# A change to a kernel

A Trainium2 kernel in raw Bass. Each change is traced through the code before it is run; then its result is given, and at the end why.

## The inputs

The reference program's inputs, by name, type and shape:

~~~text
L0_attn_x: float32 [4, 1024, 512]
L0_attn_Wqkv: float32 [512, 1536]
L0_attn_bqkv: float32 [1536]
L0_attn_Wo: float32 [512, 512]
L0_attn_bo: float32 [512]
L0_ffn_router_weight: float32 [16, 512]
L0_ffn_e_bias: float32 [16]
L0_ffn_w_up: float32 [16, 512, 256]
L0_ffn_w_down: float32 [16, 256, 512]
L0_ffn_shared_up: float32 [512, 1024]
L0_ffn_shared_down: float32 [1024, 512]
L0_c: float32 [4, 512]
L0_wmod: float32 [512, 3072]
~~~

## The kernel

This version passes the check below. Parts that the changes do not touch are left out, as marked.

~~~python
import concourse.bass as bass
from concourse import mybir
from contextlib import ExitStack
P = 128
D = 512
KC = D // P
H, DH = 16, 32
NB, S = 4, 1024
T = NB * S
NT = S // P
SCALE = float(DH) ** -0.5
MASKED = -10000.0 / SCALE
NEG = -1e30
EPS = 1e-5
PRIMED = 1
SA, CA1, GA, SB, CB1, GB, GABO = range(7)
def setup_phase(nc, K):
    f32 = mybir.dt.float32
    ALU, ACT = mybir.AluOpType, mybir.ActivationFunctionType
    ctx = ExitStack()
    with ctx:
        sb = lambda n, s, d=f32: ctx.enter_context(nc.sbuf_tensor(n, s, d))
# ... lines 23 to 36 left out
        pm = [ctx.enter_context(nc.psum_tensor(f"pmod{i}", [P, 512], f32)) for i in range(7)]
# ... lines 38 to 42 left out
        block = ctx.enter_context(nc.Block())
        @block.sync
        def _(sp):
# ... lines 46 to 51 left out
            sp.dma_start(bo4[:, :], K.bo.rearrange("(a n) -> a n", a=1).broadcast_to([NB, D])).then_inc(w_in, 16)
# ... lines 53 to 59 left out
        def _(pool):
# ... lines 61 to 67 left out
            nc.gpsimd.affine_select(out=K.ident[:, :], in_=K.ident[:, :], compare_op=ALU.not_equal, fill=1.0, base=0,
                                    pattern=[[-1, P]], channel_multiplier=1).then_inc(consts, 1)
            nc.gpsimd.affine_select(out=K.mask[:, 512 - P:512], in_=K.mask[:, 512 - P:512], compare_op=ALU.is_ge, fill=NEG, base=0,
# ... lines 71 to 83 left out
        def _(dve):
# ... lines 85 to 90 left out
            nc.vector.tensor_tensor(silu[:, :, :], cT[:, :, :], sig[:, :, :], ALU.mult).then_inc(silu_done, 1)
# ... lines 92 to 97 left out
            for i, src in ((0, 2), (1, 5)):
                dve.wait_ge(mag_done, i + 1)
                nc.vector.tensor_scalar(sgn[:, i, :], pm[src][0:NB, :], 0.0, 0.5, ALU.is_ge, ALU.subtract).then_inc(step, 1)
            dve.wait_ge(step, 6)
            for i, kind in ((0, GA), (1, GB)):
                nc.vector.scalar_tensor_tensor(modr[:, kind, :], mag[:, i, :], 0.5, sgn[:, i, :], ALU.max, ALU.mult)\
# ... lines 104 to 108 left out
            nc.vector.tensor_tensor(modr[:, GABO, :], modr[:, GA, :], bo4[:, :], ALU.mult).then_inc(step, 1)
            for k in range(KC):
                dve.wait_ge(hi_done, k + 1)
                nc.vector.tensor_tensor(K.wlo[:, k, :], wraw[:, k, :], K.whi[:, k, :].bitcast(f32), ALU.subtract)
# ... lines 113 to 133 left out
def attention_phase(nc, K):
    f32, f32r = mybir.dt.float32, mybir.dt.float32r
    ALU, ACT, AX = mybir.AluOpType, mybir.ActivationFunctionType, mybir.AxisListType
    NPAIR = H // 2
# ... lines 138 to 171 left out
    TOTAL = {k: ring.count(k) for k in set(ring)}
    assert len(ring) % 3 == 0, len(ring)
    ctx = ExitStack()
    with ctx:
        sb = lambda n, s, d=f32: ctx.enter_context(nc.sbuf_tensor(n, s, d))
        sem = lambda n: ctx.enter_context(nc.semaphore(n))
# ... lines 178 to 182 left out
        with nc.sbuf_tensor("xt", [P, NT, D], f32) as xt:
# ... lines 184 to 198 left out
        pb = lambda n, s: ctx.enter_context(nc.psum_tensor(n, s, f32))
# ... lines 200 to 231 left out
        block = ctx.enter_context(nc.Block())
        @block.sync
        def _(sp):
            with sp.Fori(0, NB) as b:
                for p in range(NPAIR):
                    if p >= NSLOT:
                        sp.wait_ge(sc_done, b * (NPAIR * NST) + NST * (p - NSLOT + 1))
                        apart(sp)
# ... lines 240 to 249 left out
                sp.dma_start(ga_bc[:, :], K.modd[bass.ds(b, 1), GA, :].broadcast_to([P, D])).then_inc(mod2_in, 16)
                sp.dma_start(gabo_bc[:, :], K.modd[bass.ds(b, 1), GABO, :].broadcast_to([P, D])).then_inc(mod2_in, 16)
                for j in range(NT):
                    if j >= 2:
                        sp.wait_ge(x1_ready, b * NT + j - 1 + PRIMED)
                    sp.dma_start(xr[:, j % 2, :], K.x[bass.ds(b * S + OUT[j] * P, P), :]).then_inc(xr_in[j % 2], 16)
                    if j >= 1:
                        sp.wait_ge(x1_ready, b * NT + j + PRIMED)
                        sp.dma_start(K.x1d[bass.ds(b * S + OUT[j - 1] * P, P), :], u[:, (j - 1) % 2, :]).then_inc(x1_out[(j - 1) % 2], 16)
                sp.wait_ge(x1_ready, b * NT + NT + PRIMED)
                sp.dma_start(K.x1d[bass.ds(b * S + OUT[NT - 1] * P, P), :], u[:, (NT - 1) % 2, :]).then_inc(x1_out[(NT - 1) % 2], 16)
# ... lines 261 to 263 left out
        def _(pool):
            def ln_rstd(f, j):
                pool.wait_ge(mv_ready, f * NT + j + 1)
                apart(pool)
# ... lines 268 to 270 left out
            def upper_off(b, p, s):
# ... lines 272 to 275 left out
                apart(pool)
                t = pr[:, g % PRB, :, off:off + P]
                nc.gpsimd.affine_select(out=t, in_=t, compare_op=ALU.is_ge, fill=0.0, base=0,
                                        pattern=[[0, 2], [1, P]], channel_multiplier=-1).then_inc(tri_done, 1)
            def normalise(b, n):
# ... lines 281 to 283 left out
                nc.gpsimd.tensor_tensor(t, t, oD[:, c, :], ALU.mult).then_inc(o_norm, 1)
# ... lines 285 to 310 left out
        def _(act):
# ... lines 312 to 328 left out
            def mt_evac(b, p):
                for z, c in enumerate(CHUNKS):
                    if z == 0 and p >= NSLOT:
                        act.wait_ge(sc_done, b * NPAIR * NST + NST * (p - NSLOT + 1))
                        apart(act)
# ... lines 334 to 356 left out
            def load_rows(f):
                with nc.allow_non_contiguous_dma(reason="512 numbers by partition"):
                    for i, kind in ((0, SA), (1, CA1)):
                        for k in range(KC):
                            act.dma_start(mod_t[:, i, k:k + 1], K.modd[bass.ds(f, 1), kind, k * P:(k + 1) * P].rearrange("a p -> p a"))\
                                .then_inc(mod_in, 16)
                for i in range(NT // 2):
                    act.dma_start(xt[:, 2 * i:2 * i + 2, :], K.x[bass.ds(f * S + i * 2 * P, 2 * P), :].rearrange("(j p) d -> p j d", p=P))\
# ... lines 365 to 404 left out
        def _(dve):
            def ln_stats(b, j):
# ... lines 407 to 412 left out
                apart(dve)
                nc.vector.bn_aggr(mv[:, j % 2, :], stats[:, j % 2, :]).then_inc(mv_ready, 1)
            def ln_norm(b, j):
                dve.wait_ge(rstd_ready, b * NT + j + 1)
                nc.vector.tensor_scalar(xt[:, j, :], xt[:, j, :], mv[:, j % 2, 0:1], rstd[:, j % 2, 1:2],
                                        ALU.subtract, ALU.mult).then_inc(xn_ready, 1)
            def split(f, j):
# ... lines 420 to 422 left out
                nc.vector.tensor_tensor(hlo[:, j, :, :], h[:, j % 2, :, :], hhi[:, :, j * P:(j + 1) * P].bitcast(f32),
                                        ALU.subtract).then_inc(hlo_ready, 1)
            def p_low(b, hg, some):
                for n in some:
# ... lines 427 to 429 left out
                    nc.vector.scalar_tensor_tensor(st[:, 2 * which + 1, c * CH:(c + 1) * CH], bank[:, :],
                                                   K.bias[:, which * KC + hg:which * KC + hg + 1],
                                                   st[:, 2 * which, c * CH:(c + 1) * CH].bitcast(f32),
                                                   ALU.add, ALU.subtract).then_inc(p_lo, 1)
            def m_reduce(b, p, n):
# ... lines 435 to 437 left out
                if k0 <= qt * P < k0 + w:
                    apart(dve)
# ... lines 440 to 444 left out
                else:
                    nc.vector.tensor_reduce(mx[:, heads[0]:heads[-1] + 1, qt, part],
                                            bank[:, 0:len(heads) * w].rearrange("p (e k) -> p e k", e=len(heads)),
                                            AX.X, ALU.max).then_inc(m_red, 1)
            def m_rows(b, p):
                base = b * NPAIR * 3 + p * 3
                dve.wait_ge(m_red, b * NPAIR * NM + (p + 1) * NM)
                nc.vector.tensor_tensor(mx[:, :, 4:NT, 0], mx[:, :, 4:NT, 0], mx[:, :, 4:NT, 1], ALU.max).then_inc(mstep, 1)
                dve.wait_ge(mstep, base + 1)
                nc.vector.tensor_scalar(negm[:, :, :], mx[:, :, :, 0].rearrange("p e t -> p t e"), MASKED, -1.0, ALU.max, ALU.mult)\
                    .then_inc(mstep, 1)
                dve.wait_ge(mstep, base + 2)
                nc.vector.tensor_copy(mhi[:, :, :], negm[:, :, :]).then_inc(mstep, 1)
                dve.wait_ge(mstep, base + 3)
                dve.wait_ge(mt_done, b * 16 + 2 * p + PRIMED)
                nc.vector.tensor_copy(S_t[:, :, 0::32], mhi[:, :, :].bitcast(f32))
                nc.vector.tensor_tensor(S_t[:, :, 1::32], negm[:, :, :], mhi[:, :, :].bitcast(f32), ALU.subtract).then_inc(s_ready, 1)
# ... lines 462 to 476 left out
            def batch(b, more):
# ... lines 478 to 499 left out
                for j in range(NT):
# ... lines 501 to 503 left out
                    nc.vector.tensor_tensor(u[:, j % 2, :], bank[:, :], ga_bc[:, :], ALU.mult).then_inc(u_ready, 1)
# ... lines 505 to 513 left out
        def _(pe):
            def bank_for(b, kind, n, more=True):
# ... lines 516 to 519 left out
                else:
# ... lines 521 to 524 left out
                    done = b * TOTAL[before] + positions[before].index(old) + 1
                    if before == "hT":
                        pe.wait_ge(h_ready, done + NT)
                    elif before == "w":
                        pe.wait_ge(u_ready, done + PRIMED)
                    else:
                        pe.wait_ge(freed[before], done)
# ... lines 532 to 565 left out
            def m_transpose(b, p):
                for z, c in enumerate(CHUNKS):
                    bank = bank_for(b, "mt", 2 * p + z)
                    pe.wait_ge(s_ready, b * NPAIR + p + 1)
                    apart(pe)
# ... lines 571 to 649 left out
def apart(eng):
    eng.nop(nofuse=True)
class Kept:
    pass
def program_a(nc, K, ctx):
    f32, f32r, bf16 = mybir.dt.float32, mybir.dt.float32r, mybir.dt.bfloat16
    sb = lambda n, s, d=f32: ctx.enter_context(nc.sbuf_tensor(n, s, d))
    K.ident = sb("ident", [P, P])
    K.expo = sb("expo", [P, 4])
    a = ExitStack()
    with a:
        sb = lambda n, s, d=f32: a.enter_context(nc.sbuf_tensor(n, s, d))
        K.whi = sb("whi", [P, KC, 3 * D], f32r)
        K.wlo = sb("wlo", [P, KC, 3 * D], f32r)
        K.wo = sb("wo_sb", [P, KC, D])
        K.bias = sb("bias", [P, 3 * KC])
        K.mask = sb("mask", [P, 512])
        K.V = sb("V", [P, NT * D + DH])
        K.S = sb("S", [P, NT, 64])
        K.stk = sb("stk", [P, NSLOT, 2, 2, S], f32r)
        with nc.sbuf_tensor("ones_row", [P, S // 4], f32) as K.ones_row:
            setup_phase(nc, K)
        attention_phase(nc, K)
E = 16
# ... lines 674 to 676 left out
EI = 256
EC = EI // P
CH = 512
TPC = CH // P
NCH = T // CH
T_FROM = FC - TPC
NTILE = T // P
REGION = T + P
NET = (2 * T + E * (P - 1)) // P
DUMMY = E * REGION
ROWS = DUMMY + P
AHEAD = 3
XR = 4
WR = 8
RAW = 3
WX = KC * EI
WN = WX + EC * D
SLOT = 2 * WX
assert WX == EC * D
def fetch_weights(nc, K, e):
    z = e % RAW
    nc.gpsimd.dma_start(K.raw[:, z, 0:WX].rearrange("p (k n) -> p k n", k=KC),
# ... lines 699 to 714 stand in the diff
    nc.gpsimd.tensor_tensor(dn[:, :, 1, :], K.raw[:, z, WX:WN].rearrange("p (k n) -> p k n", k=EC),
                            dn[:, :, 0, :].bitcast(mybir.dt.float32), mybir.AluOpType.subtract).then_inc(K.w_ready, 1)
def shared_phase(nc, K):
    f32, f32r, bf16, u32 = mybir.dt.float32, mybir.dt.float32r, mybir.dt.bfloat16, mybir.dt.uint32
    ALU, ACT, AX = mybir.AluOpType, mybir.ActivationFunctionType, mybir.AxisListType
    ctx = ExitStack()
    with ctx:
        sb = lambda n, s, d=f32: ctx.enter_context(nc.sbuf_tensor(n, s, d))
        pb = lambda n, s: ctx.enter_context(nc.psum_tensor(n, s, f32))
        sem = lambda n: ctx.enter_context(nc.semaphore(n))
        xb, h2 = [None, None], [None, None]
        for par in range(2):
            xb[par], h2[par] = sb(f"xb{par}", [P, TPC, D]), sb(f"h2_{par}", [P, TPC, D])
        ahi = sb("ahi", [P, FC, CH], f32r)
        alo = sb("alo", [P, FC, CH], f32r)
        dn_own = sb("dn_own", [P, FC - 2, D])
        turned = sb("turned", [P, 2, 2, KC, CH], f32r)
        thi, tlo = turned[:, :, 0, :, :], turned[:, :, 1, :, :]
        bc = sb("bc", [P, 2, 3, D])
        stats = sb("stats2", [P, TPC, 6])
        mv = sb("mv2", [P, TPC, 2])
# ... lines 736 to 757 left out
        upb = [pb(f"up{i}", [P, CH]) for i in range(2)]
        dnb = [pb(f"dn{i}", [P, D]) for i in range(2)]
        xb_in = [sem(f"xb_in{i}") for i in range(2)]
        bc_in = [sem(f"bc_in{i}") for i in range(2)]
        bn, mv_ready, var_eps, rstd_ready = sem("bn2"), sem("mv2_ready"), sem("var_eps2"), sem("rstd2_ready")
        h2_scaled, h2_ready = sem("h2_scaled"), sem("h2_ready")
        t_done, thi_ready, tlo_ready = sem("t2_done"), sem("thi_ready"), sem("tlo_ready")
        r_done, s_ready, step = sem("r_done"), sem("sig_ready"), sem("route_step")
        chosen_ready, place_done, slots_ready = sem("chosen_ready"), sem("place_done"), sem("slots_ready")
        sent = [sem(f"sent{i}") for i in range(2)]
        up_done, relu_ready, sq_ready, ahi_ready, alo_ready = (sem(n) for n in
            ("up_done", "relu_ready", "sq_ready", "ahi_ready", "alo_ready"))
        dn_done, y_scaled, y_ready = sem("dn_done"), sem("y_scaled"), sem("y_ready")
        y_out = [sem(f"y_out{i}") for i in range(2)]
        K.rwhi = sb("rwhi", [P, KC, E], f32r)
        K.rwlo = sb("rwlo", [P, KC, E], f32r)
        K.ebias = sb("ebias", [P, E])
        K.order = sb("order", [P, E])
        K.region = sb("region", [P, E])
        K.gtri = sb("gtri", [P, NG, NG])
        K.tri = sb("tri", [P, P], bf16)
        K.ones = sb("ones", [P, P], bf16)
        kf, jf, ef = sb("kf", [P, NTILE]), sb("jf", [P, 1]), sb("ef", [P, E])
        k_i, j_i, e_i = (sq[:, 0, at:at + n].bitcast(mybir.dt.int32) for at, n in ((0, NTILE), (NTILE, 1), (2 * NTILE, E)))
        scratch = bc[:, 0, :, :].rearrange("p a d -> p (a d)")
# ... lines 783 to 790 stand in the diff
                  (slice(2, 4), h2[1][:, :, :].rearrange("p j d -> p (j d)").rearrange("p (k n) -> p k n", k=2))]
        dn_raw = [(slice(0, FC - 2), dn_own[:, :, :]), (slice(FC - 2, FC), y[:, :, :])]
        raw_in, rw_in, hi_done, lo_done, rw_t, rw_split = (sem(n) for n in
            ("c_raw_in", "rw_in", "c_hi_done", "c_lo_done", "rw_t", "rw_split"))
        dn_in, dn_hi, dn_lo, rw_hi, zero_out, zeroed, consts = (sem(n) for n in ("dn_in", "dn_hi", "dn_lo", "rw_hi", "zero_out", "c_zeroed", "c_consts"))
        lg_copied, lt_done = sem("lg_copied"), sem("lt_done")
        iotas, table_step, pads_known, padded = sem("iotas"), sem("table_step"), sem("pads_known"), sem("padded")
        in_columns, in_rows = sem("in_columns"), sem("in_rows")
        block = ctx.enter_context(nc.Block())
        def rounds(first, loop, chunk):
            first()
            with loop as i:
                chunk(2 * i, 0, i)
                chunk(2 * i + 1, 1, i + 1)
            chunk(NCH - 2, 0, NB - 1)
            chunk(NCH - 1, 1, None)
        @block.sync
        def _(sp):
            def load_tile(r, par, j):
                sp.dma_start(xb[par][:, j, :], K.x1d[bass.ds(r * CH + j * P, P), :]).then_inc(xb_in[par], 16)
            def load_rows(b, par):
                sp.dma_start(bc[:, par, :, :], K.modd[bass.ds(b, 1), SB:GB + 1, :].broadcast_to([P, 3, D])).then_inc(bc_in[par], 16)
            def first():
                sp.dma_start(rw_raw, K.rw).then_inc(rw_in, 16)
                sp.dma_start(K.ebias[:, :], K.eb.rearrange("(a n) -> a n", a=1).broadcast_to([P, E])).then_inc(rw_in, 16)
# ... lines 816 to 828 left out
            def chunk(q, par, b):
                more = not isinstance(q, int)
                if not more and q == NCH - 1:
                    sp.wait_ge(pads_known, 1)
                    for e in range(E):
                        row = sp.value_load(K.padi[0:1, e:e + 1], min_val=e * REGION, max_val=e * REGION + T)
                        sp.dma_start(K.xs[bass.ds(row, P), :], zero[:, :]).then_inc(padded, 16)
                for j in range(TPC):
                    sp.wait_ge(y_ready, q * TPC + j + 1 + PRIMED)
                    sp.dma_start(K.part[bass.ds(q * CH + j * P, P), :], y[:, j % 2, :]).then_inc(y_out[j % 2], 16)
# ... lines 839 to 850 left out
        def _(pool):
            def inverse_deviation(r):
                pool.wait_ge(mv_ready, r * TPC + TPC)
                apart(pool)
                nc.gpsimd.tensor_scalar(rstd[:, 0, :], mv[:, :, 1], EPS, None, ALU.add).then_inc(var_eps, 1)
                pool.wait_ge(var_eps, r + 1)
                nc.gpsimd.tensor_tensor(rstd[:, 1, :], rstd[:, 0, :], K.expo[:, 0:TPC], ALU.pow).then_inc(rstd_ready, 1)
            def low(q, m):
                pool.wait_ge(ahi_ready, q * FC + m + 1)
                nc.gpsimd.tensor_tensor(alo[:, m, :], sq[:, m % 2, :], ahi[:, m, :].bitcast(f32), ALU.subtract).then_inc(alo_ready, 1)
            def send(par, n):
                c, j = n // TPC, n % TPC
                nc.gpsimd.indirect_dma_start(out=K.xs, out_offset=bass.IndirectOffsetOnAxis(ap=slotu[:, par, c, j:j + 1], axis=0),
                                             in_=h2[par][:, j, :], in_offset=None).then_inc(sent[par], 16)
            def chunk(q, par, b):
                n = 0
                for m in range(FC):
                    if b is None and 1 <= m <= RAW:
                        fetch_weights(nc, K, m - 1)
                    low(q, m)
                    if m == 1 and b is not None:
                        inverse_deviation(q + 1)
                    if m == 2:
                        pool.wait_ge(slots_ready, q + 1)
                        apart(pool)
                    for _ in range((0, 0, 1, 1, 1, 1, 2, 2)[m]):
                        send(par, n)
                        n += 1
# ... lines 879 to 886 stand in the diff
                    if j == TPC - 1:
                        pool.wait_ge(sent[par], (q - par) * (TPC * 16) + TPC * 2 * 16)
                        apart(pool)
                    pool.wait_ge(y_scaled, q * TPC + j + 1 + PRIMED)
                    nc.gpsimd.tensor_tensor(y[:, j % 2, :], y[:, j % 2, :], xb[par][:, j, :], ALU.add).then_inc(y_ready, 1)
            def first():
                nc.gpsimd.iota(k_i, pattern=[[P, NTILE]], base=0, channel_multiplier=0).then_inc(iotas, 1)
                nc.gpsimd.iota(j_i, pattern=[[1, 1]], base=0, channel_multiplier=1).then_inc(iotas, 1)
                nc.gpsimd.iota(e_i, pattern=[[1, E]], base=0, channel_multiplier=0).then_inc(iotas, 1)
                nc.gpsimd.memset(zero[:, :], 0.0).then_inc(zeroed, 1)
                nc.gpsimd.memset(K.tri[:, :], 1.0).then_inc(zeroed, 1)
                nc.gpsimd.memset(K.ones[:, :], 1.0)
                nc.gpsimd.memset(K.expo[:, :], -0.5).then_inc(zeroed, 1)
                pool.wait_ge(zeroed, 3)
                nc.gpsimd.affine_select(out=K.tri[:, :], in_=K.tri[:, :], compare_op=ALU.is_gt, fill=0.0, base=0,
                                        pattern=[[1, P]], channel_multiplier=-1).then_inc(consts, 1)
                inverse_deviation(0)
                pool.wait_ge(dn_hi, 1)
                for ks, at in dn_raw:
                    last = nc.gpsimd.tensor_tensor(K.dnlo[:, ks, :], at, K.dnhi[:, ks, :].bitcast(f32), ALU.subtract)
                last.then_inc(dn_lo, 1)
# ... lines 908 to 950 left out
        def _(dve):
            STEPS_R = 32
            def ln_stats(r, par, b):
# ... lines 954 to 957 left out
                apart(dve)
                for j in range(TPC):
                    nc.vector.bn_aggr(mv[:, j, :], stats[:, j, :]).then_inc(mv_ready, 1)
            def ln_norm(r, par, b, j):
# ... lines 962 to 965 left out
                nc.vector.scalar_tensor_tensor(hj, xb[par][:, j, :], mv[:, j, 0:1], bc[:, par, 1, :], ALU.subtract, ALU.mult)\
                    .then_inc(h2_scaled, 1)
                dve.wait_ge(h2_scaled, r * TPC + j + 1)
                nc.vector.scalar_tensor_tensor(hj, hj, rstd[:, 1, j:j + 1], bc[:, par, 0, :], ALU.mult, ALU.add).then_inc(h2_ready, 1)
            def low(r, par, j):
                dve.wait_ge(thi_ready, r * TPC + j + 1)
                nc.vector.tensor_tensor(tlo[:, par, :, j * P:(j + 1) * P], tp[j % 2][:, :, :],
                                        thi[:, par, :, j * P:(j + 1) * P].bitcast(f32), ALU.subtract).then_inc(tlo_ready, 1)
# ... lines 974 to 980 left out
            def route(r, par):
                n[0] = 0
                then = step_of(r)
                tt, ts, red = nc.vector.tensor_tensor, nc.vector.tensor_scalar, nc.vector.tensor_reduce
                dve.wait_ge(s_ready, r + 1 + PRIMED)
                then(tt(sbias[:, :, :], s_[:, :, :], K.ebias[:, :].unsqueeze(1).broadcast_to([P, TPC, E]), ALU.add))
                v = sbias[:, :, :].rearrange("p t (g a b) -> p t g a b", a=2, b=2)
                tt(g2[:, 0, :, :], v[:, :, :, 0, 0], v[:, :, :, 0, 1], ALU.max)
                tt(g2[:, 1, :, :], v[:, :, :, 1, 0], v[:, :, :, 1, 1], ALU.max)
                tt(g2[:, 2, :, :], v[:, :, :, 0, 0], v[:, :, :, 0, 1], ALU.min)
                then(tt(g2[:, 3, :, :], v[:, :, :, 1, 0], v[:, :, :, 1, 1], ALU.min))
                tt(g2[:, 4, :, :], g2[:, 0, :, :], g2[:, 1, :, :], ALU.min)
                tt(g2[:, 5, :, :], g2[:, 2, :, :], g2[:, 3, :, :], ALU.max)
                then(tt(g2[:, 0, :, :], g2[:, 0, :, :], g2[:, 1, :, :], ALU.max))
                then(tt(g2[:, 1, :, :], g2[:, 4, :, :], g2[:, 5, :, :], ALU.max))
                then(tt(g2[:, 2, :, :], g2[:, 0, :, :], g2[:, 1, :, :], ALU.add))
                gi = g2[:, 2, :, :].unsqueeze(2).broadcast_to([P, TPC, NG, NG])
                gj = g2[:, 2, :, :].unsqueeze(3).broadcast_to([P, TPC, NG, NG])
                tt(cmp[:, 0], gi, gj, ALU.is_gt)
                then(tt(cmp[:, 1], gi, gj, ALU.is_equal))
                then(tt(cmp[:, 1], cmp[:, 1], K.gtri[:, :, :].unsqueeze(1).broadcast_to([P, TPC, NG, NG]), ALU.mult))
                then(tt(cmp[:, 0], cmp[:, 0], cmp[:, 1], ALU.add))
                then(red(rank[:, :, :], cmp[:, 0], AX.X, ALU.add))
                then(ts(rank[:, :, :], rank[:, :, :], float(2), None, ALU.is_lt))
                masked = m16[:, 0, :, :]
                then(tt(masked.rearrange("p t (g i) -> p t g i", i=GSZ), sbias[:, :, :].rearrange("p t (g i) -> p t g i", i=GSZ),
                        rank[:, :, :].unsqueeze(3).broadcast_to([P, TPC, NG, GSZ]), ALU.mult))
                order = K.order[:, :].unsqueeze(1).broadcast_to([P, TPC, E])
                for c in range(2):
                    then(red(top[:, 0, :, 0], masked, AX.X, ALU.max))
                    then(tt(m16[:, 1, :, :], masked, top[:, 0, :, :].broadcast_to([P, TPC, E]), ALU.is_equal))
                    then(tt(m16[:, 1, :, :], m16[:, 1, :, :], order, ALU.mult))
                    then(red(top[:, 1, :, 0], m16[:, 1, :, :], AX.X, ALU.max))
                    nc.vector.tensor_copy(K.choice[:, c, bass.ds(r * TPC, TPC)], top[:, 1, :, 0])
                    then(tt(oh[:, c, :, :], order, top[:, 1, :, :].broadcast_to([P, TPC, E]), ALU.is_equal))
                    if c == 0:
                        then(nc.vector.scalar_tensor_tensor(m16[:, 0, :, :], oh[:, 0, :, :], -3e38, masked, ALU.mult, ALU.add))
                nc.vector.tensor_tensor(chosen[:, :, :], oh[:, 0, :, :], oh[:, 1, :, :], ALU.add).then_inc(chosen_ready, 1)
                for c in range(2):
                    last = tt(m16[:, 1 + c, :, :], oh[:, c, :, :], s_[:, :, :], ALU.mult)
                then(last)
                red(ws[:, 0, :], m16[:, 1, :, :], AX.X, ALU.add)
                then(red(ws[:, 1, :], m16[:, 2, :, :], AX.X, ALU.add))
                then(tt(ws[:, 2, :], ws[:, 0, :], ws[:, 1, :], ALU.add))
                then(ts(ws[:, 2, :], ws[:, 2, :], 1e-20, None, ALU.add))
                then(nc.vector.reciprocal(ws[:, 3, :], ws[:, 2, :]))
                for c in range(2):
                    tt(K.wts[:, c, bass.ds(r * TPC, TPC)], ws[:, c, :], ws[:, 3, :], ALU.mult)
            def place_rows(r, par):
                then = step_of(r)
                tt, red = nc.vector.tensor_tensor, nc.vector.tensor_reduce
                dve.wait_ge(place_done, r + 1)
                then(tt(place[:, :, :], pl[:, 0:TPC * E].rearrange("p (t e) -> p t e", e=E),
                        K.count[:, :].unsqueeze(1).broadcast_to([P, TPC, E]), ALU.add))
                then(tt(K.count[:, :], K.count[:, :], pl[:, TPC * E:(TPC + 1) * E], ALU.add))
                then(tt(place[:, :, :], place[:, :, :], K.region[:, :].unsqueeze(1).broadcast_to([P, TPC, E]), ALU.add))
                for c in range(2):
                    last = tt(m16[:, 1 + c, :, :], place[:, :, :], oh[:, c, :, :], ALU.mult)
                then(last)
                for c in range(2):
                    last = red(slotf[:, c, :], m16[:, 1 + c, :, :], AX.X, ALU.add)
                then(last)
                nc.vector.tensor_copy(K.slots[:, :, bass.ds(r * TPC, TPC)], slotf[:, :, :])
                nc.vector.tensor_copy(slotu[:, par, :, :], slotf[:, :, :]).then_inc(slots_ready, 1)
                assert n[0] == STEPS_R, n[0]
            made = [0]
            def table(ins):
                made[0] += 1
                ins.then_inc(table_step, 1)
                dve.wait_ge(table_step, made[0])
            tt, ts, red = nc.vector.tensor_tensor, nc.vector.tensor_scalar, nc.vector.tensor_reduce
            def count_tiles():
                nc.vector.memset(ones_e, 1.0)
                table(tt(more, K.count[:, :].unsqueeze(2).broadcast_to([P, E, NTILE]),
                         kf[:, :].unsqueeze(1).broadcast_to([P, E, NTILE]), ALU.is_gt))
                ts(padf, ef[:, :], float(REGION), None, ALU.mult)
                table(red(ntile, more, AX.X, ALU.add))
                table(tt(padf, padf, K.count[:, :], ALU.add))
                nc.vector.tensor_copy(K.padi[:, :], padf).then_inc(pads_known, 1)
            def place_tiles():
                table(nc.vector.tensor_tensor_scan(ends, ones_e, ntile, 0.0, ALU.mult, ALU.add))
# ... lines 1062 to 1068 stand in the diff
                table(tt(inside, inside, other, ALU.subtract))
# ... lines 1070 to 1081 stand in the diff
                table(tt(rowf[:, 3:4], rowf[:, 3:4], rowf[:, 1:2], ALU.add))
                ts(rowf[:, 3:4], rowf[:, 3:4], float(DUMMY), None, ALU.add).then_inc(in_columns, 1)
            def copy_tables():
                dve.wait_ge(in_rows, 1)
                nc.vector.tensor_copy(K.eid[0:1, :], tp[0][0:1, 0, 0:NET])
                nc.vector.tensor_copy(K.xrow[0:1, :], tp[0][0:1, 1, 0:NET])
                nc.vector.tensor_copy(K.eslot[0:1, :], tp[0][0:1, 2, 0:NET])
            def move_rows():
                bc_ = K.choice[:, :, :].rearrange("p c t -> p (c t)").unsqueeze(2).broadcast_to([P, 2 * NTILE, E])
                bx = lambda a: a.unsqueeze(1).broadcast_to([P, 2 * NTILE, E])
                ts(order_e, ef[:, :], -1.0, float(E), ALU.mult, ALU.add)
                table(ts(shift, base, float(DUMMY), None, ALU.add))
                table(tt(mine, bc_, bx(order_e), ALU.is_equal))
                table(tt(mine, mine, bx(shift), ALU.mult))
                table(red(moved, mine, AX.X, ALU.add))
                table(tt(moved, K.slots[:, :, :].rearrange("p c t -> p (c t)"), moved, ALU.subtract))
                nc.vector.tensor_copy(K.rows[:, :, :].rearrange("p c t -> p (c t)"), moved)
            def square(q, m):
                dve.wait_ge(relu_ready, q * FC + m + 1 + PRIMED)
                if m >= 2:
                    dve.wait_ge(alo_ready, q * FC + m - 1 + PRIMED)
                else:
                    dve.wait_ge(alo_ready, q * FC + PRIMED)
                nc.vector.tensor_tensor(sq[:, m % 2, :], relu[:, m % 2, :], relu[:, m % 2, :], ALU.mult).then_inc(sq_ready, 1)
            def scaled(q, par, j):
                dve.wait_ge(dn_done, q * TPC + j + 1)
                dve.wait_ge(y_out[j % 2], q * (TPC // 2 * 16) + j // 2 * 16 + PRIMED)
                nc.vector.tensor_tensor(y[:, j % 2, :], dnb[j % 2][:, :], bc[:, par, 2, :], ALU.mult).then_inc(y_scaled, 1)
            def first():
                for e in range(E):
                    nc.vector.memset(K.order[:, e:e + 1], float(E - e))
                    nc.vector.memset(K.region[:, e:e + 1], float(e * REGION))
# ... lines 1114 to 1124 left out
                nc.vector.tensor_tensor(K.rwlo[:, :, :], tp[0][:, :, 0:E], K.rwhi[:, :, :].bitcast(f32), ALU.subtract).then_inc(rw_split, 1)
# ... lines 1126 to 1131 left out
                for ks, at in up_raw:
                    last = nc.vector.tensor_tensor(K.uplo[:, ks, :], at, K.uphi[:, ks, :].bitcast(f32), ALU.subtract)
# ... lines 1134 to 1167 left out
        def _(pe):
# ... lines 1169 to 1184 left out
            def logits_by_token(r):
                pe.wait_ge(lg_copied, r + 1)
                apart(pe)
# ... lines 1188 to 1199 left out
            def up(q, par, m):
# ... lines 1201 to 1235 left out
            def chunk(q, par, b):
                for m in range(FC):
                    up(q, par, m)
                    if m == 1:
                        places(q)
                    if b is not None and m >= T_FROM:
                        transposes(q + 1, 1 - par, m - T_FROM)
                pe.wait_ge(dn_lo, 1)
                down(q, 0)
                if b is not None:
                    router(q + 1, 1 - par)
                else:
                    pe.wait_ge(in_columns, 1)
                    for n in range(3):
                        last = nc.tensor.transpose(tp[0][0:1, n, 0:NET], rowf[0:NET, 2 + n:3 + n], K.ident[0:NET, 0:NET])
                    last.then_inc(in_rows, 1)
                down(q, 1, range(FC // 2))
                if b is not None:
                    logits_by_token(q + 1)
                down(q, 1, range(FC // 2, FC))
                down(q, 2)
                down(q, 3)
            rounds(first, pe.Fori(0, NCH // 2 - 1), chunk)
# ... lines 1259 to 1265 stand in the diff
    with ExitStack() as over:
        sb = lambda n, s, d=f32: over.enter_context(nc.sbuf_tensor(n, s, d))
        K.wup_s, K.wdn_s = sb("wup_e", [P, WR * SLOT], f32r), sb("wdn_e", [P, WR * SLOT], f32r)
        K.raw = sb("raw_e", [P, RAW, WN])
    with ExitStack() as a:
        sb = lambda n, s, d=f32: a.enter_context(nc.sbuf_tensor(n, s, d))
        K.uphi = sb("uphi", [P, KC, F], f32r)
        K.uplo = sb("uplo", [P, KC, F], f32r)
# ... lines 1274 to 1280 stand in the diff
    ctx = ExitStack()
    with ctx:
        sb = lambda n, s, d=f32: ctx.enter_context(nc.sbuf_tensor(n, s, d))
        pb = lambda n, s: ctx.enter_context(nc.psum_tensor(n, s, f32))
        sem = lambda n: ctx.enter_context(nc.semaphore(n))
        sb("weights_e", [P, 2 * WR * SLOT + RAW * WN])
        wup, wdn = K.wup_s, K.wdn_s
        w_ready, d_done = K.w_ready, K.d_done
        eid, eslot, xrow, endi = K.eid, K.eslot, K.xrow, K.endi
        x = sb("x_e", [P, XR, D])
        xhi, xlo = sb("xhi_e", [P, 2, KC, P], f32r), sb("xlo_e", [P, 2, KC, P], f32r)
        cross = sb("cross_e", [P, 2, EI])
        h1 = sb("h1_e", [P, EI])
        a = sb("a_e", [P, 2, EI])
        ahi, alo = sb("ahi_e", [P, 2, EC, P], f32r), sb("alo_e", [P, 2, EC, P], f32r)
        y = sb("y_e", [P, XR, D])
        txb = [pb(f"tx{i}", [P, KC, P]) for i in range(2)]
        ub = [pb(f"ue{i}", [P, 512]) for i in range(2)]
        tab = [pb(f"ta{i}", [P, 512]) for i in range(2)]
        db = [pb(f"de{i}", [P, D]) for i in range(2)]
        x_in = [sem(f"xe_in{i}") for i in range(XR)]
# ... lines 1302 to 1305 left out
        block = ctx.enter_context(nc.Block())
        FULL = (NET - AHEAD) // XR * XR
        def rounds(eng, round_):
# ... lines 1309 to 1313 left out
            for j in range(FULL, NET):
# ... lines 1315 to 1317 left out
        def has(j):
            return not known(j) or 0 <= j < NET
# ... lines 1320 to 1323 left out
        def _(sp):
            def load(j, k, s):
                if has(j + k if known(j) else j):
                    t = j + k
                    wait(sp, tx_done, t - XR + 1)
                    row = sp.value_load(xrow[0:1, t:t + 1] if known(t) else xrow[0:1, bass.ds(t, 1)], min_val=0, max_val=ROWS - P)
                    sp.dma_start(x[:, (s + k) % XR, :], K.xs[bass.ds(row, P), :]).then_inc(x_in[(s + k) % XR], 16)
            def store(j, s):
                if has(j):
                    wait(sp, y_ready, j + 1)
                    sp.dma_start(K.ys[bass.ds(j * P, P), :], y[:, s, :]).then_inc(y_out[s], 16)
            sp.sem_inc(d_done, PRIMED)
            for t in range(AHEAD):
                load(t - 2 * AHEAD, 2 * AHEAD, (t - 2 * AHEAD) % XR)
            for j in range(-AHEAD, 0):
                load(j, 2 * AHEAD, j % XR)
            L = (NET - 2 * AHEAD) // XR * XR
            with sp.Fori(0, L // XR) as i:
                for s in range(XR):
                    load(i * XR + s, 2 * AHEAD, s)
                    store(i * XR + s, s)
            for j in range(L, NET):
                load(j, 2 * AHEAD, j % XR)
                store(j, j % XR)
            for s in range(XR):
                sp.wait_ge(y_out[s], 16 * len(range(s, NET, XR)))
        @block.gpsimd
# ... lines 1351 to 1362 stand in the diff
        @block.scalar
        def _(act):
            def round_(j, s):
                if has(j + 3 if known(j) else j):
                    act.wait_ge(tx_done, j + 4)
                    wait(act, u_done, j + 2)
                    nc.scalar.activation(xhi[:, (s + 3) % 2, :, :], txb[(s + 3) % 2][:, :, :], ACT.Copy).then_inc(xhi_ready, 1)
                if has(j + 2 if known(j) else j):
                    act.wait_ge(u_done, j + 3)
                    wait(act, h1_ready, j + 1)
                    nc.scalar.activation(cross[:, s % 2, :], ub[s % 2][:, EI:2 * EI], ACT.Copy).then_inc(cross_ready, 1)
                if has(j + 1 if known(j) else j):
                    act.wait_ge(ta_done, j + 2)
                    wait(act, d_done, j + PRIMED)
                    nc.scalar.activation(ahi[:, (s + 1) % 2, :, :], tab[(s + 1) % 2][:, 0:EC * P].rearrange("p (k t) -> p k t", k=EC), ACT.Copy).then_inc(ahi_ready, 1)
                if has(j):
                    act.wait_ge(d_done, j + 1 + PRIMED)
                    if known(j):
                        wait(act, y_out[s], j // XR * 16)
                    else:
                        act.wait_ge(y_out[s], (j - s) * (16 // XR))
                    nc.scalar.activation(y[:, s, :], db[s % 2][:, :], ACT.Copy).then_inc(y_ready, 1)
            rounds(act, round_)
        @block.vector
        def _(dve):
            def round_(j, s):
                if has(j + 3 if known(j) else j):
                    split = dve.value_load(eid[0:1, j + 3:j + 4] if known(j) else eid[0:1, bass.ds(j + 3, 1)], min_val=2, max_val=2 * E)
                    dve.wait_ge(w_ready, split)
                    apart(dve)
                    dve.wait_ge(xhi_ready, j + 4)
                    z = (s + 3) % 2
                    nc.vector.tensor_tensor(xlo[:, z, :, :], txb[z][:, :, :], xhi[:, z, :, :].bitcast(f32), ALU.subtract).then_inc(xlo_ready, 1)
                if has(j + 2 if known(j) else j):
# ... lines 1397 to 1401 left out
                    nc.vector.scalar_tensor_tensor(a[:, s % 2, :], h1[:, :], 0.0, h1[:, :], ALU.max, ALU.mult).then_inc(a_ready, 1)
                if has(j + 1 if known(j) else j):
                    dve.wait_ge(ahi_ready, j + 2)
                    z = (s + 1) % 2
                    nc.vector.tensor_tensor(alo[:, z, :, :], tab[z][:, 0:EC * P].rearrange("p (k t) -> p k t", k=EC),
                                            ahi[:, z, :, :].bitcast(f32), ALU.subtract).then_inc(alo_ready, 1)
            rounds(dve, round_)
        @block.tensor
        def _(pe):
            slot = {}
            def offset(t):
                at = eslot[0:1, t:t + 1] if known(t) else eslot[0:1, bass.ds(t, 1)]
                return nc.values_load(at, engines=[mybir.EngineType.PE], min_val=0, max_val=(WR - 1) * SLOT,
                                      skip_runtime_bounds_check_because="the table holds multiples of SLOT below WR * SLOT")
            def part(w, at, size, off):
                return w[:, at:at + (WR - 1) * SLOT + size][:, bass.ds(off, size)]
            def round_(j, s):
                if has(j + 2 if known(j) else j):
                    slot[s + 2] = offset(j + 2)
                    w = slot[s + 2]
                if has(j):
                    w_down = slot[s] if s >= 2 else offset(j)
# ... lines 1424 to 1444 left out
                if has(j + 1 if known(j) else j):
                    pe.wait_ge(a_ready, j + 2)
                    wait(pe, alo_ready, j)
                    for k in range(EC):
                        last = nc.tensor.transpose(tab[(s + 1) % 2][:, k * P:(k + 1) * P], a[:, (s + 1) % 2, k * P:(k + 1) * P], K.ident[:, :])
                    last.then_inc(ta_done, 1)
                if has(j):
                    pe.wait_ge(alo_ready, j + 1)
                    wait(pe, y_ready, j - 1)
                    terms = [(a_, h, k) for k in range(EC) for a_, h in ((ahi, 0), (ahi, 1), (alo, 0))]
# ... lines 1455 to 1457 left out
                    last.then_inc(d_done, 1)
            rounds(pe, round_)
def combine_phase(nc, K):
    f32, u32 = mybir.dt.float32, mybir.dt.uint32
    ALU = mybir.AluOpType
    ctx = ExitStack()
    with ctx:
        sb = lambda n, s, d=f32: ctx.enter_context(nc.sbuf_tensor(n, s, d))
        sem = lambda n: ctx.enter_context(nc.semaphore(n))
        gb = sb("gb_f", [P, 2, D])
        base = sb("base_f", [P, 2, TPC, D])
# ... lines 1469 to 1477 left out
        block = ctx.enter_context(nc.Block())
        @block.sync
        def _(sp):
            def load(c, par, b, done):
                if done is not None:
                    sp.wait_ge(z_ready, done)
                sp.dma_start(gb[:, par, :], K.modd[bass.ds(b, 1), GB, :].broadcast_to([P, D])).then_inc(gb_in[par], 16)
                sp.dma_start(base[:, par, :, :], K.part[bass.ds(c * CH, CH), :].rearrange("(j p) d -> p j d", p=P)).then_inc(base_in[par], 16)
            def store(c, par):
                for j in range(TPC):
                    sp.wait_ge(z_ready, c * TPC + j + 1)
                    sp.dma_start(K.out[bass.ds(c * CH + j * P, P), :], z[:, par, j, :]).then_inc(out_sent[par], 16)
# ... lines 1490 to 1502 left out
        def _(pool):
            with pool.Fori(0, NB) as b:
                for par in range(2):
                    pool.wait_ge(idx_ready, 2 * b + par + 1)
                    apart(pool)
                    for j in range(TPC):
                        for c in range(2):
                            nc.gpsimd.indirect_dma_start(out=g[:, par, j, c, :], out_offset=None, in_=K.ys,
                                                         in_offset=bass.IndirectOffsetOnAxis(ap=idx[:, par, c, j:j + 1], axis=0))\
                                .then_inc(g_in[par][j], 16)
        @block.vector
        def _(dve):
            def indices(c, par):
                nc.vector.tensor_copy(w[:, par, :, :], K.wts[:, :, bass.ds(c * TPC, TPC)])
                nc.vector.tensor_copy(idx[:, par, :, :], K.rows[:, :, bass.ds(c * TPC, TPC)]).then_inc(idx_ready, 1)
            def chunk(b, par):
# ... lines 1519 to 1522 left out
                for j in range(TPC):
# ... lines 1524 to 1526 left out
                    nc.vector.tensor_scalar(zj, g[:, par, j, 0, :], w[:, par, 0, j:j + 1], None, ALU.mult).then_inc(first_done, 1)
                    dve.wait_ge(first_done, n + 1)
                    nc.vector.scalar_tensor_tensor(zj, g[:, par, j, 1, :], w[:, par, 1, j:j + 1], zj, ALU.mult, ALU.add).then_inc(both_done, 1)
                    dve.wait_ge(both_done, n + 1)
                    nc.vector.tensor_tensor(zj, zj, gb[:, par, :], ALU.mult).then_inc(gated, 1)
                    dve.wait_ge(gated, n + 1)
                    nc.vector.tensor_tensor(zj, zj, base[:, par, j, :], ALU.add).then_inc(z_ready, 1)
# ... lines 1534 to 1545 left out
def block_kernel(nc, x, Wqkv, bqkv, Wo, bo, rw, eb, wup, wdn, sup, sdn, c, wmod, out):
    f32, u32 = mybir.dt.float32, mybir.dt.uint32
    K = Kept()
    K.x = x.rearrange("b s d -> (b s) d")
    K.out = out.rearrange("b s d -> (b s) d")
    K.Wqkv, K.bqkv, K.Wo, K.bo, K.rw, K.eb, K.wup, K.wdn, K.sup, K.sdn, K.c, K.wmod = (
        Wqkv, bqkv, Wo, bo, rw, eb, wup, wdn, sup, sdn, c, wmod)
    K.modd = nc.dram_tensor("modd", [NB, 7, D], f32, kind="Internal").ap()
    K.x1d = nc.dram_tensor("x1d", [T, D], f32, kind="Internal").ap()
    K.part = nc.dram_tensor("part", [T, D], f32, kind="Internal").ap()
    K.xs = nc.dram_tensor("xs", [ROWS, D], f32, kind="Internal").ap()
    K.ys = nc.dram_tensor("ys", [NET * P, D], f32, kind="Internal").ap()
    with ExitStack() as ctx:
        K.count = ctx.enter_context(nc.sbuf_tensor("count", [P, E], f32))
        K.wts = ctx.enter_context(nc.sbuf_tensor("wts", [P, 2, NTILE], f32))
        K.slots = ctx.enter_context(nc.sbuf_tensor("slots", [P, 2, NTILE], f32))
        K.choice = ctx.enter_context(nc.sbuf_tensor("choice", [P, 2, NTILE], f32))
        K.rows = ctx.enter_context(nc.sbuf_tensor("rows", [P, 2, NTILE], u32))
# ... lines 1564 to 1587 left out
~~~

## The check

Each version is built for the chip and then run in the instruction-level simulator with its race detector on. The run must end, and the outputs must be finite and agree with the reference within bounds. A version can fail by a data race, a semaphore race, a deadlock, NaN or inf, wrong values, a read of memory that it has not written, or a refusal by the build. The simulator fills memory that was never written with NaN and refuses most reads of bytes that still belong to an earlier tile.

## Change 1, to the kernel above

~~~diff
--- before.py
+++ after.py
@@ -699,16 +699,18 @@
                         K.wup[e, :, :].rearrange("(k p) n -> p k n", p=P)).then_inc(K.raw_in[z], 16)
     nc.gpsimd.dma_start(K.raw[:, z, WX:WN].rearrange("p (k n) -> p k n", k=EC),
                         K.wdn[e, :, :].rearrange("(k p) n -> p k n", p=P)).then_inc(K.raw_in[z], 16)
-def split_high(nc, K, e):
-    z, w = e % RAW, e % WR
-    up = K.wup_s[:, w * SLOT:(w + 1) * SLOT].rearrange("p (k h n) -> p k h n", k=KC, h=2)
-    dn = K.wdn_s[:, w * SLOT:(w + 1) * SLOT].rearrange("p (k h n) -> p k h n", k=EC, h=2)
+def slot_views(K, slot):
+    up = K.wup_s[:, bass.ds(slot, SLOT)].rearrange("p (k h n) -> p k h n", k=KC, h=2)
+    dn = K.wdn_s[:, bass.ds(slot, SLOT)].rearrange("p (k h n) -> p k h n", k=EC, h=2)
+    return up, dn
+def split_high(nc, K, e, slot):
+    z = e % RAW
+    up, dn = slot_views(K, slot)
     nc.gpsimd.tensor_copy(up[:, :, 0, :], K.raw[:, z, 0:WX].rearrange("p (k n) -> p k n", k=KC)).then_inc(K.whi_ready, 1)
     nc.gpsimd.tensor_copy(dn[:, :, 0, :], K.raw[:, z, WX:WN].rearrange("p (k n) -> p k n", k=EC)).then_inc(K.whi_ready, 1)
-def split_low(nc, K, e):
-    z, w = e % RAW, e % WR
-    up = K.wup_s[:, w * SLOT:(w + 1) * SLOT].rearrange("p (k h n) -> p k h n", k=KC, h=2)
-    dn = K.wdn_s[:, w * SLOT:(w + 1) * SLOT].rearrange("p (k h n) -> p k h n", k=EC, h=2)
+def split_low(nc, K, e, slot):
+    z = e % RAW
+    up, dn = slot_views(K, slot)
     nc.gpsimd.wait_ge(K.whi_ready, 2 * e + 2)
     nc.gpsimd.tensor_tensor(up[:, :, 1, :], K.raw[:, z, 0:WX].rearrange("p (k n) -> p k n", k=KC),
                             up[:, :, 0, :].bitcast(mybir.dt.float32), mybir.AluOpType.subtract).then_inc(K.w_ready, 1)
@@ -783,8 +785,9 @@
         more = scratch[:, 0:E * NTILE].rearrange("p (e k) -> p e k", k=NTILE)
         mine = scratch[:, 0:2 * NTILE * E].rearrange("p (n e) -> p n e", e=E)
         own = scratch[:, 2 * NTILE * E:]
-        ntile, ones_e, ends, starts, base, inside, other, padf, order_e, shift, rowf = (own[:, n * E:(n + 1) * E] for n in range(11))
-        moved = own[:, 11 * E:11 * E + 2 * NTILE]
+        ntile, ones_e, ends, starts, base, inside, other, padf, order_e, shift, rowf, rank_e, slot_e, pick = (own[:, n * E:(n + 1) * E] for n in range(14))
+        moved = own[:, 14 * E:14 * E + 2 * NTILE]
+        gone = scratch[:, 0:E * E].rearrange("p (e f) -> p e f", f=E)
         rw_raw = relu[0:E, 0, :]
         zero = sb("zero", [P, D])
         up_raw = [(slice(0, 2), xb[1][:, :, :].rearrange("p j d -> p (j d)").rearrange("p (k n) -> p k n", k=2)),
@@ -879,8 +882,8 @@
                 for j in range(TPC):
                     if b is None and j < EARLY:
                         pool.wait_ge(K.raw_in[j], 32)
-                        split_high(nc, K, j)
-                        split_low(nc, K, j)
+                        split_high(nc, K, j, 0)
+                        split_low(nc, K, j, 0)
                     if b is None and EARLY <= j < 2 * EARLY:
                         pool.wait_ge(K.w_ready, 2 * (j - EARLY) + 2)
                         fetch_weights(nc, K, j - EARLY + RAW)
@@ -1062,7 +1065,20 @@
                 table(tt(starts, ends, ntile, ALU.subtract))
                 table(ts(base, starts, -float(P), -float(DUMMY), ALU.mult, ALU.add))
                 table(nc.vector.scalar_tensor_tensor(base, ef[:, :], float(REGION), base, ALU.mult, ALU.add))
-                nc.vector.tensor_scalar(K.endi[:, :], ends, float(PRIMED), None, ALU.add)
+                table(ts(pick, ntile, 1.0, None, ALU.min))
+                table(nc.vector.tensor_tensor_scan(rank_e, ones_e, pick, 0.0, ALU.mult, ALU.add))
+                table(tt(rank_e, rank_e, pick, ALU.subtract))
+                table(ts(slot_e, rank_e, float(WR), None, ALU.is_ge))
+                for r in range(2 * WR, E, WR):
+                    table(nc.vector.scalar_tensor_tensor(slot_e, rank_e, float(r), slot_e, ALU.is_ge, ALU.add))
+                ts(pick, rank_e, float(WR), None, ALU.add)
+                table(nc.vector.scalar_tensor_tensor(slot_e, slot_e, -float(WR), rank_e, ALU.mult, ALU.add))
+                ts(slot_e, slot_e, float(SLOT), None, ALU.mult)
+                table(tt(gone, rank_e.unsqueeze(2).broadcast_to([P, E, E]), pick.unsqueeze(1).broadcast_to([P, E, E]), ALU.is_ge))
+                nc.vector.tensor_copy(K.wslot[:, :], slot_e)
+                table(tt(gone, gone, ntile.unsqueeze(1).broadcast_to([P, E, E]), ALU.mult))
+                table(red(pick, gone, AX.X, ALU.add))
+                nc.vector.tensor_scalar(K.endi[:, :], pick, float(PRIMED), None, ALU.add)
             def find_tiles():
                 ts(inside, starts, jf[:, 0:1], None, ALU.is_le)
                 table(ts(other, ends, jf[:, 0:1], None, ALU.is_le))
@@ -1070,12 +1086,11 @@
                 red(rowf[:, 2:3], other, AX.X, ALU.add)
                 table(red(rowf[:, 0:1], inside, AX.X, ALU.add))
                 table(ts(rowf[:, 2:3], rowf[:, 2:3], float(E - 1), None, ALU.min))
+                tt(pick, inside, slot_e, ALU.mult)
                 table(tt(other, inside, base, ALU.mult))
             def list_tiles():
                 red(rowf[:, 1:2], other, AX.X, ALU.add)
-                table(ts(rowf[:, 4:5], rowf[:, 2:3], float(WR), -float(WR), ALU.is_ge, ALU.mult))
-                table(tt(rowf[:, 4:5], rowf[:, 4:5], rowf[:, 2:3], ALU.add))
-                ts(rowf[:, 4:5], rowf[:, 4:5], float(SLOT), None, ALU.mult)
+                red(rowf[:, 4:5], pick, AX.X, ALU.add)
                 table(ts(rowf[:, 2:3], rowf[:, 2:3], 2.0, 2.0, ALU.mult, ALU.add))
                 table(ts(rowf[:, 3:4], jf[:, :], float(P), None, ALU.mult))
                 table(tt(rowf[:, 3:4], rowf[:, 3:4], rowf[:, 0:1], ALU.mult))
@@ -1259,7 +1274,7 @@
 def program_c(nc, K, ctx):
     f32, f32r, bf16 = mybir.dt.float32, mybir.dt.float32r, mybir.dt.bfloat16
     i32 = mybir.dt.int32
-    K.padi, K.endi = (ctx.enter_context(nc.sbuf_tensor(n, [P, E], i32)) for n in ("padi", "endi"))
+    K.padi, K.endi, K.wslot = (ctx.enter_context(nc.sbuf_tensor(n, [P, E], i32)) for n in ("padi", "endi", "wslot"))
     K.eid, K.eslot, K.xrow = (ctx.enter_context(nc.sbuf_tensor(n, [P, NET], i32)) for n in ("eid", "eslot", "xrow"))
     K.raw_in = [ctx.enter_context(nc.semaphore(f"raw_e_in{i}")) for i in range(RAW)]
     K.whi_ready, K.w_ready, K.d_done = (ctx.enter_context(nc.semaphore(n)) for n in ("whi_e_ready", "we_ready", "de_done"))
@@ -1274,7 +1289,7 @@
         K.dnhi = sb("dnhi", [P, FC, D], f32r)
         K.dnlo = sb("dnlo", [P, FC, D], f32r)
         shared_phase(nc, K)
-EARLY = 2
+EARLY = 1
 def expert_phase(nc, K):
     f32, f32r, i32 = mybir.dt.float32, mybir.dt.float32r, mybir.dt.int32
     ALU, ACT, AX = mybir.AluOpType, mybir.ActivationFunctionType, mybir.AxisListType
@@ -1351,12 +1366,12 @@
         def _(pool):
             for e in range(EARLY, E):
                 pool.wait_ge(K.raw_in[e % RAW], (e // RAW + 1) * 32)
-                if e >= WR:
-                    done = pool.value_load(endi[0:1, e - WR:e - WR + 1], min_val=1, max_val=NET + 1)
-                    pool.wait_ge(d_done, done)
-                    apart(pool)
-                split_high(nc, K, e)
-                split_low(nc, K, e)
+                done = pool.value_load(endi[0:1, e:e + 1], min_val=1, max_val=NET + 1)
+                pool.wait_ge(d_done, done)
+                apart(pool)
+                slot = pool.value_load(K.wslot[0:1, e:e + 1], min_val=0, max_val=(WR - 1) * SLOT)
+                split_high(nc, K, e, slot)
+                split_low(nc, K, e, slot)
                 if e + RAW < E:
                     pool.wait_ge(K.w_ready, 2 * e + 2)
                     fetch_weights(nc, K, e + RAW)
~~~

### Trace

1. Hunks in order.
- `split_high`/`split_low` take a `slot` offset, and `slot_views` slices `wup_s` and `wdn_s` by `bass.ds(slot, SLOT)`.
- The scratch carve gains `rank_e, slot_e, pick` and `gone`; `moved` moves to `14 * E`.
- The early Pool calls pass slot 0.
- `place_tiles` builds ranks, slots, `K.wslot`, and a new `K.endi`.
- `find_tiles`/`list_tiles` form `rowf[:, 4:5]` from `inside * slot_e`.
- `K.wslot` is allocated as [P, 16] int32.
- `EARLY` goes 2 -> 1.
- The Pool expert loop loads `done` and `slot` for every e.

2. Carve. `scratch` is 3*512 = 1536 wide. `own` starts at 2*32*16 = 1024, leaving 512. New use is 14*16 + 64 = 288, so it fits. All of `own` lies in `bc[:, 0, 2, :]`, as before. `gone` occupies 0:256 and overlaps `more` (0:512), whose reader `table(red(ntile, more...))` is waited on before `place_tiles`. `mine` overlaps `gone`, but `move_rows` writes only scratch whose readers were closed by `table(red(pick, gone...))`, if it is called after `place_tiles`; it needs `base`, which is made there.

3. Rank arithmetic. `pick = min(ntile, 1)`. The scan with multiplier `ones_e` gives an inclusive count, and subtracting `pick` makes it exclusive. Take ntile = [3,0,2,...]: pick 1,0,1; inclusive 1,1,2; rank 0,1,1. `slot_e = rank >= 8`; `range(16, 16, 8)` is empty; then -8*slot_e + rank. Rank 15 gives 7 and rank 8 gives 0. SLOT = 2*4*256 = 2048, so the maximum is 14336, exact in fp32 and equal to the `max_val` (WR-1)*SLOT. A slice ends at 16384, the tensor width.

4. Are the same-engine reads waited for? The Trainium skill states that Vector program order alone does not make a read after write safe, and that a semaphore or an intervening op removes the hazard. `ts(pick, rank_e, 8)` is followed by `table(stt(slot_e...))`, a later Vector instruction whose completion is waited on, before `gone` reads `pick`. `ts(slot_e, SLOT)` is followed by `table(tt(gone...))` before `tensor_copy(K.wslot, slot_e)`. `tt(pick, inside, slot_e)` is followed by `table(tt(other...))` before `red(rowf[:, 4:5], pick)`. `inside` was itself closed by `table(tt(inside, inside, other, subtract))`. Each read has a waited-on instruction in front of it. The `tt(pick...)` write follows the `K.endi` read of `pick` in a FIFO queue, with several waits between them. All these Vector operands start at partition 0.

5. `gone[e, f] = rank_e >= rank_f + 8`, multiplied by ntile[f] and summed over f. This is the number of tiles in ranks up to rank_e - 8. Nonempty experts take ranks in tile order, so the sum is the end index of the expert that last used e's slot. Adding PRIMED gives 1 to 80; NET = (8192 + 2032)//128 = 79, so the bounds 1..NET+1 hold.

6. `rowf[:, 4:5]`. For a real tile, `inside` is one-hot, giving its slot. For a tile past the end `inside` is all zero, so the slot is 0 where it used to be 7. Is slot 0 then written and stable? Its `eid` is min(16, 15)*2 + 2 = 32, so DVE's `wait_ge(w_ready, split)` demands every split. Expert 0 always has rank 0 and writes slot 0, so the contents are finite. Column 4 completes before the later tables and the final op carrying `in_columns`, on which PE waits.

7. Empty experts. Expert 1 (empty) and expert 2 share rank 1, slot 1. Expert 2 overwrites expert 1. The only reader of expert 1's copy is its own `split_low`. For e + 3 < 16, `wait_ge(K.w_ready, 2 * e + 2)` stands between. For e = 13..15 it is absent. Could `split_high(14)` overtake `split_low(13)`'s read? The Trainium skill describes Pool cores each serving fixed partitions and proceeding in order through instructions. The operands cover identical partitions, so a core finishes its share of N before N+1. The two low writes are likewise in order, and `whi_ready >= 2 * e + 2` precedes the second. No cross-core read arises.

8. Do PE reads stay apart from a rewrite? Expert e waits for `d_done` past the last tile of rank_e - 8; `d_done` is attached to that tile's last down matmul, and matmuls complete in program order. Tiles of ranks rank_e - 7 .. rank_e - 1 use the other seven slots. A trailing empty expert of rank R writes R mod 8 under the same guard. A past-the-end tile reads slot 0 only after the DVE wait of 32. The PE waits of the up matmuls are left out, but that chain is unchanged.

9. Deadlock. Tile j's `alo` is made in DVE round j-1, after waits for tile j+2's expert; PE may look about 3 tiles ahead. Expert e awaits the last tile of rank_e - 8, and three tiles on reaches at most rank_e - 5, whose expert number is below e. Past-the-end tiles needing 32 come only after every rank below rank_15, at least 7 ranks later, so lookahead does not reach them. With ranks in place of raw expert numbers, runs of empty experts no longer matter.

10. New waits of 1 for e = 1..7: can different increments meet them? `sp.sem_inc(d_done, PRIMED)` precedes SP's loads, and PE's first increment depends on a load's data. The priming increment is therefore ordered first. ACT's `wait(act, d_done, j + PRIMED)` at j = 0 already uses the same value.

11. EARLY = 1. Chunk 7: at j = 0 it waits for `raw_in[0]` 32 and splits expert 0. At j = 1 it waits for `w_ready` 2 and fetches expert 3. The expert loop runs e = 1: `raw_in[1]` >= 32, then fetch 4; e = 2 fetches 5; e = 3 waits for 64 on `raw_in[0]`; e = 12 fetches 15. No fetch is doubled or missing. The early write to slot 0 stands where it stood, and slot 1 is no longer touched early.

12. Build legality. `.rearrange` on a register-offset slice exists in passing code on DRAM (`K.x[bass.ds(...)]`), and register-offset SBUF operands exist in `K.choice[:, c, bass.ds(...)]`. Is `.bitcast(f32)` on such a view accepted? The element size is equal and the offset keeps its unit. Pool holds 30 unrolled `value_load` results instead of 8; SP already unrolls 16 plus the expert ones. The register limit is not printed and the Trainium skill does not say. `K.wslot` adds 64 bytes per partition; a full total cannot be formed. `K.wslot` and `K.endi` are written in the shared block, before the expert block reads them.

13. Weighing. No ordering or value fault was found. The riskiest access is Pool's register-offset write into a slot that PE may still read, closed by `pool.wait_ge(d_done, done)` with the rank-based `endi`. What remains is builder risk over registers or dynamic views. The version is expected to pass.

Verdict before the run: it passes the check (chance of passing: 80 in 100).

### Result

The version failed with a data race.

~~~text
RaceCondition: Single-core race (core 0)
WRITE(wup_e) without proper synchronization with prior op READ(wup_e) which is Pool instruction #703, but this WRITE is only synchronized with Pool instructions through #702.
Prior Instruction I-13063 :  PL TensorTensor out=[dt.float32r@wup_e_set:R[Pool_tmp_13068][[16384, 128], [512, 4], [1, 256]]] in=[dt.float32@raw_e_set+2048:[[6144, 128], [1, 1024]], dt.float32@wup_e_set:R[Pool_tmp_13057][[16384, 128], [512, 4], [1, 256]]] op=AluOpType.subtract  update:S[we_ready]++1
Current Instruction I-13098 :  PL TensorCopy out=[dt.float32r@wup_e_set:R[Pool_tmp_13101][[16384, 128], [512, 4], [1, 256]]] in=[dt.float32@raw_e_set+4096:[[6144, 128], [1, 1024]]]  update:S[whi_e_ready]++1
~~~

## Trying a fix

Step 7 named this pair, then excused it by core order, which the detector does not accept. `raw_e_set+2048` is e = 13, `+4096` e = 14. Prior #703 increments `we_ready`; Pool waited for #702's `whi_e_ready` only. The `K.w_ready` wait must run for every expert.

~~~diff
--- before.py
+++ after.py
@@ -1373,6 +1373,6 @@
                 split_high(nc, K, e, slot)
                 split_low(nc, K, e, slot)
+                pool.wait_ge(K.w_ready, 2 * e + 2)
                 if e + RAW < E:
-                    pool.wait_ge(K.w_ready, 2 * e + 2)
                     fetch_weights(nc, K, e + RAW)
         @block.scalar
~~~

`K.w_ready` at `2 * e + 2` counts both low subtractions of expert e, so every read and write of its slot ends before the next `split_high`, for 13 to 15 as for earlier experts. The counted increments are Pool's own and already issued, so no deadlock can follow; expert 0 has its wait in the shared block. The remaining risk is a fault hidden behind this one, in the last experts or in tiles past the end. A pass is likely. Chance of passing: 86 in 100.

The patched version passed the check.

The run confirms that the missing `K.w_ready` wait was the fault. The patch cures it and keeps the whole change; it was not run on a chip. The forecast's "every read and write of its slot ends" holds for Pool only: PE's reads are bounded by `d_done`. "must run for every expert" is too wide, since nothing refills after expert 15. Given up is only the overlap of refills 13 with 14 and 14 with 15 where their slots differ; up to expert 12 the wait already stood.

## Why change 1 failed

The deciding rule comes from the message: where Pool overwrites what its own earlier instruction used, the check wants that instruction's completion awaited. Static slots protected the old code: 13 % 8 = 5 and 14 % 8 = 6 never overlap. By the new rank arithmetic experts 13 and 14 share a slot exactly when expert 13 has no tile. The message prints registers and not offsets, so that the run had this case is inferred.

On the chip (not run) both operands start at partition 0 with 128 partitions, and each Q7 core finishes its share before the next instruction. By that account only the checker objects, and the patch makes explicit an order that the chip already keeps for this pair.

The trace in hindsight. Step 7 went wrong. It found the exact place: "For e = 13..15 it is absent. Could `split_high(14)` overtake `split_low(13)`'s read?" It then closed the question with "a core finishes its share of N before N+1". That is an argument about the chip, while the forecast was about a race detector that wants a semaphore. The assumption that the detector accepts Pool program order was never tested.

The printed code hinted otherwise: `split_low` waits on `whi_ready` for Pool's own copies over the same partitions, and `inverse_deviation` waits on `var_eps` for Pool's own add before the power.

Step 13 repeats the omission: "No ordering or value fault was found", naming PE against Pool as the riskiest access. `d_done` there bounds PE's reads of an older rank and says nothing of Pool's last subtraction. The builder risks raised in step 12 did not materialise: the patched version keeps the register offsets and passed.

To carry over. When static ring slots become register offsets that two consecutive refills may share, check for a completion wait between each refill and the previous one's last read or write of the slot on the same Pool queue, above all in the final iterations where a conditional wait drops out.
